# A change to a kernel

A Trainium2 kernel in raw Bass. Each change is traced through the code before it is run; then its result is given, and at the end why.

## The inputs

From the reference program:

~~~python
kernel_name = 'mk_decoder_postln_d1_seqx_r4_3bb6c2'
~~~

The reference program's inputs, by name, type and shape:

~~~text
x: float32 [8, 112, 256]
ctx_1024: float32 [8, 375, 256]
mask_Bx1xSxS2_ik1: int32 [8, 1, 112, 375]
L0_attn_Wq: float32 [256, 256]
L0_attn_bq: float32 [256]
L0_attn_Wk: float32 [2, 256, 256]
L0_attn_bk: float32 [2, 256]
L0_attn_Wv: float32 [2, 256, 256]
L0_attn_bv: float32 [2, 256]
L0_attn_Wo: float32 [256, 256]
L0_attn_bo: float32 [256]
L0_attn_ln_g: float32 [256]
L0_attn_ln_b: float32 [256]
L0_xattn_wq: float32 [256, 256]
L0_xattn_wk: float32 [256, 256]
L0_xattn_wv: float32 [256, 256]
L0_xattn_wo: float32 [256, 256]
L0_xattn_bq: float32 [256]
L0_xattn_bk: float32 [256]
L0_xattn_bv: float32 [256]
L0_xattn_bo: float32 [256]
L0_ffn_gate_w: float32 [8, 256]
L0_ffn_expert_bias: float32 [8]
L0_ffn_w_up: float32 [8, 352, 256]
L0_ffn_w_down: float32 [8, 256, 352]
L0_ffn_shared_w_up: float32 [352, 256]
L0_ffn_shared_w_down: float32 [256, 352]
~~~

## The kernel

This version passes the check below. Parts that the changes do not touch are left out, as marked.

~~~python
from contextlib import ExitStack
import numpy as np
import concourse.bass as bass
from concourse import mybir
F32 = mybir.dt.float32
BF16 = mybir.dt.bfloat16
F32R = mybir.dt.float32r
I32 = mybir.dt.int32
U32 = mybir.dt.uint32
ALU = mybir.AluOpType
ACT = mybir.ActivationFunctionType
AX = mybir.AxisListType
B, S, C = 8, 112, 256
T = 375
H, D = 16, 16
E, HID = 8, 352
P = 128
CT = C // P
KT, KP = 3, T // 3
TP = T + 1
HPT = P // D
HG = 4
NG = H // HG
UNITS = NG * KT
HT = 3
HLAST = HID - (HT - 1) * P
HIDP = HT * P
UP = 4
NUP = E * HT // UP
NPROJ = 5 * C
NQK = 3 * C
QKH = NQK // D
EPS = 1e-5
SHIFT = -20.0
MASKED = -1e30
NEWTON = 3
NSTEPS = 4 * NEWTON + 2
NROUTE, NSPLIT = 7, 4
MAGIC = float(0x5F3759DF)
C_ID, C_BLK, C_HM, C_TRI, C_END = 0, P, 2 * P, 2 * P + HPT, 2 * P + HPT + E * E
def program(nc, x_rows, x_cols, ctx_cols, mask_cols, consts, expert_pick, w_proj, b_proj, w_out1, b_out1, ln_g, ln_b,
            w_x, b_q2, b_k2, b_v2, b_out2, gate_w, expert_bias, w_up, w_down, sh_up, sh_down, out):
    with ExitStack() as ctx:
        def sb(name, shape, dt=F32):
            return ctx.enter_context(nc.sbuf_tensor(name, shape, dt))
        def two(name, shape, dt=F32):
            return [sb(f"{name}{n}", shape, dt) for n in range(2)]
        def bank(name):
            return ctx.enter_context(nc.psum_tensor(name, [P, 512], F32))
        def sem(name):
            return ctx.enter_context(nc.semaphore(name))
        def sems(name, n):
            return [sem(f"{name}{k}") for k in range(n)]
        cst = sb("cst", [P, C_END])
        ident = cst[:, C_ID:C_ID + P]
# ... lines 56 to 67 left out
        wkvh = sb("wkvh", [P, 2, CT, C], F32R)
        wkvl = sb("wkvl", [P, 2, CT, C], F32R)
        bq2 = sb("bq2", [P, CT])
        bk2 = sb("bk2", [P, CT])
# ... lines 72 to 121 left out
        qs = sb("qs", [P, CT, S])
        qh = sb("qh", [P, CT, S], F32R)
        ql = sb("ql", [P, CT, S])
        qzh = two("qzh", [P, CT, HPT, S], F32R)
        qzl = two("qzl", [P, CT, HPT, S], F32R)
        kTh = two("kTh", [P, CT, TP], F32R)
        kTl = two("kTl", [P, CT, TP], F32R)
        va = two("va", [KP, KT, H, 2 * D])
# ... lines 130 to 134 left out
        mv_x = [sb(f"mv_x{n}", [S, 2]) for n in range(3)]
        ve_x = [sb(f"ve_x{n}", [S, 1]) for n in range(3)]
        rs_x = [sb(f"rs_x{n}", [S, 1]) for n in range(3)]
        uc = [sb(f"uc{n}", [KP, HG, S]) for n in range(2)]
        pe_ = [sb(f"pe{n}", [KP, HG, S]) for n in range(3)]
        oT = sb("oT", [P, NG, S])
        rec = sb("rec", [S, H])
        ob = sb("ob", [S, C])
        obT = sb("obT", [P, CT, S])
        xb2 = sb("xb2", [S, C])
        z2 = xb2
# ... lines 146 to 169 left out
        pa0, pa1, pb, pv, pc, pd = bank("pa0"), bank("pa1"), bank("pb"), bank("pv"), bank("pc"), bank("pd")
        ps = [bank("ps0"), bank("ps1")]
# ... lines 172 to 182 left out
        a_proj, a_z = sems("a_proj", 3), sems("a_z", 3)
# ... lines 184 to 193 left out
        a_qz = sems("a_qz", CT)
        k_mm, k_hi, k_lo, v_mm, v_out = (
            sems("k_mm", CT), sems("k_hi", CT), sems("k_lo", CT), sems("v_mm", 2), sems("v_out", 2))
        b_score, b_clip, b_exp, b_pv = (
            sems("b_score", 2), sems("b_clip", 2), sems("b_exp", 2), sems("b_pv", 3))
        b_oT, b_otr, b_rec, b_o, b_obT, b_obTc, b_wo, b_xb = (
            sem("b_oT"), sem("b_otr"), sem("b_rec"), sem("b_o"), sem("b_obT"), sem("b_obTc"), sem("b_wo"),
            sem("b_xb"))
        c_x2T, c_x2Tc, c_gate, c_tanh = sem("c_x2T"), sem("c_x2Tc"), sem("c_gate"), sem("c_tanh")
        c_route = sem("c_route")
# ... lines 204 to 206 left out
        c_sup, c_srelu, c_ssq, c_down = sem("c_sup"), sem("c_srelu"), sem("c_ssq"), sem("c_down")
        def turns(n, k, ring=2):
            return UNITS // ring * (n - 1) + k // ring + 1
        def bodies(eng, body):
            for i in range(-1, 2):
                body(i // 2, i % 2, True, i >= 0, i >= 1, False, i)
            with eng.Fori(1, B // 2 - 1) as j:
                for off in range(2):
                    body(j, off, True, True, True, True, 2 + off)
            for i in range(B - 2, B + 2):
                body(i // 2, i % 2, i + 1 < B, i < B, i - 1 < B, True, i)
        def tiled(ap, n):
            return ap.rearrange("p (t s) -> p t s", t=n)
        block = ctx.enter_context(nc.Block())
        @block.sync
        def _(sp):
            def rows(ap, n):
                return ap.rearrange("(a n) -> a n", a=1).broadcast_to([S, n])
            def tiles(ap):
                return ap.rearrange("(t p) n -> p t n", p=P)
            def load(batch, p):
                sp.dma_start(xc[p], x_cols[batch]).then_inc(in_x[p], 16)
                sp.dma_start(xr[p][:, :], x_rows[batch]).then_inc(in_x[p], 16)
                sp.dma_start(cc[p][:, :, 0:T], ctx_cols[batch]).then_inc(in_c[p], 16)
                sp.dma_start(mraw[p][:, :, :], mask_cols[batch]).then_inc(in_c[p], 16)
            sp.dma_start(cst[:, :], consts).then_inc(l_const, 16)
            for k in range(3):
                lo, hi = 2 * C * k, min(2 * C * k + 2 * C, NPROJ)
                sp.dma_start(wp[:, :, lo:hi], tiles(w_proj)[:, :, lo:hi]).then_inc(l_proj[k], 16)
                if k == 0:
                    sp.dma_start(xc[0], x_cols[0]).then_inc(in_x[0], 16)
                    sp.dma_start(xr[0][:, :], x_rows[0]).then_inc(in_x[0], 16)
                    sp.dma_start(bp[:, :], rows(b_proj, NPROJ)).then_inc(l_bias, 16)
            sp.dma_start(cc[0][:, :, 0:T], ctx_cols[0]).then_inc(in_c[0], 16)
            sp.dma_start(mraw[0][:, :, :], mask_cols[0]).then_inc(in_c[0], 16)
            sp.dma_start(wkv, w_x[1:3].rearrange("w (t p) n -> p w t n", p=P)).then_inc(l_x, 16)
            for m, w in enumerate((0, 3)):
                sp.dma_start(wqo[:, m, :, :], tiles(w_x[w])).then_inc(l_x, 16)
            sp.dma_start(bq2[:, :], b_q2).then_inc(l_x, 16)
            sp.dma_start(bk2[:, :], b_k2).then_inc(l_x, 16)
            sp.dma_start(lng[:, :], ln_g).then_inc(l_out, 16)
            sp.dma_start(lnb[:, :], ln_b).then_inc(l_out, 16)
            sp.dma_start(bv2[:, :], b_v2).then_inc(l_out, 16)
            sp.dma_start(wo1[:, :, :], tiles(w_out1)).then_inc(l_out, 16)
            sp.dma_start(bo1[:, :], rows(b_out1, C)).then_inc(l_out, 16)
            sp.dma_start(bo2[:, :], rows(b_out2, C)).then_inc(l_out, 16)
            load(1, 1)
            sp.dma_start(gw[:, :, :], tiles(gate_w)).then_inc(l_shared, 16)
            sp.dma_start(eb[:, :], rows(expert_bias, E)).then_inc(l_shared, 16)
            sp.dma_start(pick[:, :, :], expert_pick).then_inc(l_shared, 16)
            sp.dma_start(su[:, :, 0:HID], tiles(sh_up)).then_inc(l_shared, 16)
            sp.dma_start(sd[:, :, :], tiles(sh_down[0:(HT - 1) * P, :])).then_inc(l_shared, 16)
            sp.dma_start(sdl[:, :], sh_down[(HT - 1) * P:HID, :]).then_inc(l_shared, 16)
            def body(j, off, has_f, has_a, has_b, has_c, i):
                p = off
                n = 2 * j + off
                if 1 <= i < B - 1:
                    q = 1 - p
                    sp.wait_ge(a_xh, n)
                    sp.wait_ge(a_xl, n)
                    sp.wait_ge(a_xb, n)
                    sp.wait_ge(a_ch, n)
                    sp.wait_ge(a_cl, n)
                    sp.wait_ge(a_mneg, n)
                    load(n + 1, q)
                if has_c:
                    sp.wait_ge(n_x[2], n - 1)
                    sp.dma_start(out[n - 2], yo[p][:, :]).then_inc(stored[p], 16)
            bodies(sp, body)
            for p in range(2):
                sp.wait_ge(stored[p], 16 * (B // 2 + 1))
        @block.gpsimd
        def _(pool):
# ... lines 280 to 286 left out
            def expert_up():
                for k in range(3):
                    pool.wait_ge(c_wh[k], 1)
                    pool.wait_ge(c_wl[k], 1)
                for t in range(CT):
                    pool.dma_start(wu[:, t, :, 0:HID], w_up.rearrange("e (t p) n -> t p e n", p=P)[t]).then_inc(l_moe, 16)
                nc.gpsimd.memset(wu[:, :, :, HID:HIDP], 0.0).then_inc(c_pad, 1)
                nc.gpsimd.memset(su[:, :, HID:HIDP], 0.0).then_inc(c_pad, 1)
            def expert_down():
                pool.wait_ge(c_kvh, 1)
                pool.wait_ge(c_kvl, 1)
                for t in range(HT - 1):
                    pool.dma_start(wd[:, t, :, :], w_down[:, t * P:(t + 1) * P, :].rearrange("e p n -> p e n")).then_inc(
                        l_moe, 16)
                pool.dma_start(wdl[:, :, :], w_down[:, (HT - 1) * P:HID, :].rearrange("e p n -> p e n")).then_inc(l_moe, 16)
            def rstd(s_in, s_out, ve, rs, n):
                pool.wait_ge(s_in, 3 * n)
                nc.gpsimd.tensor_tensor(rs[:, :], ve[:, :], neg_half[0:S, :], ALU.pow).then_inc(s_out, 1)
            def body(j, off, has_f, has_a, has_b, has_c, i):
# ... lines 306 to 351 left out
                if has_c:
                    pool.wait_ge(c_srelu, n - 1)
                    nc.gpsimd.tensor_tensor(hs2[:, :, :], hsr[:, :, :], hsr[:, :, :], ALU.mult).then_inc(c_ssq, 1)
                if has_f and i >= 0:
                    pool.wait_ge(a_xh, n + 2)
# ... lines 357 to 369 left out
                if has_c:
                    for u in range(NUP - 1):
                        pool.wait_ge(c_relu[u % 2], NUP // 2 * (n - 2) + u // 2 + 1)
                        nc.gpsimd.tensor_tensor(h2[u][:, :, :], hr[u % 2][:, :, :], hr[u % 2][:, :, :],
                                                ALU.mult).then_inc(c_sq[u % 2], 1)
                if has_a:
                    pool.wait_ge(a_qh, n + 1)
                    nc.gpsimd.tensor_tensor(
                        qzh[p][:, 1, :, :], qh[:, 1, :].bitcast(F32).unsqueeze(1).broadcast_to([P, HPT, S]),
                        head_mask.unsqueeze(2).broadcast_to([P, HPT, S]), ALU.mult)
                if has_c:
                    rstd(n_stat[2], n_rs[2], ve_x[2], rs_x[2], n - 1)
                if has_a:
                    pool.wait_ge(a_ql, n + 1)
                    nc.gpsimd.tensor_tensor(
                        qzl[p][:, 1, :, :], ql[:, 1, :].unsqueeze(1).broadcast_to([P, HPT, S]),
                        head_mask.unsqueeze(2).broadcast_to([P, HPT, S]), ALU.mult).then_inc(a_qz[1], 1)
            bodies(pool, body)
        @block.scalar
        def _(act):
            def narrow(dst, src, s_out):
                nc.scalar.copy(dst, src).then_inc(s_out, 1)
            for k in range(3):
                lo, hi = 2 * C * k, min(2 * C * k + 2 * C, NPROJ)
# ... lines 394 to 401 left out
            def body(j, off, has_f, has_a, has_b, has_c, i):
                p, q = off, 1 - off
                n = 2 * j + off
                def relu(u):
                    act.wait_ge(c_up[u % 2], NUP // 2 * (n - 2) + u // 2 + 1)
                    if u >= 2:
                        act.wait_ge(c_sq[u % 2], NUP // 2 * (n - 2) + u // 2)
                    nc.scalar.activation(hr[u % 2][:, :, :], tiled((pc, pb)[u % 2][:, 0:UP * S], UP),
                                         ACT.Relu).then_inc(c_relu[u % 2], 1)
                for k in range(UNITS):
                    if k == 0:
                        if has_c:
                            act.wait_ge(b_pv[(UNITS - 1) % 3], UNITS // 3 * (n - 1))
                            nc.scalar.copy(oT[:, :, :], tiled(pv[:, 0:NG * S], NG)).then_inc(b_oT, 1)
                    if has_a and k == 0:
                        act.wait_ge(a_y, n + 1)
                        nc.scalar.activation(ysq[:, :], y[:, :], ACT.Square, bias=one_col[0:S, :]).then_inc(a_sq, 1)
                    if has_a and k in (1, 2):
                        h = k - 1
                        act.wait_ge(k_mm[h], n + 1)
                        nc.scalar.activation(kTh[p][:, h, :], (pb, pc)[h][:, 0:TP], ACT.Identity,
                                             bias=bk2[:, h:h + 1]).then_inc(k_hi[h], 1)
                    if has_c and k == 1:
                        act.wait_ge(b_obT, n - 1)
                        nc.scalar.copy(obT[:, :, :], tiled(pd[:, 0:CT * S], CT)).then_inc(b_obTc, 1)
                    if has_a and k == 3:
                        act.wait_ge(v_mm[0], n + 1)
                        nc.scalar.copy(va[p][:, 0:2, :, 0:D],
                                       pb[0:KP, :].rearrange("p (t h d) -> p t h d", t=2, d=D)).then_inc(v_out[0], 1)
                    if has_c and k == 6:
                        act.wait_ge(c_sT, n - 1)
                        nc.scalar.copy(sT[:, :], pc[0:3 * E, 0:S // 2].bitcast(BF16)).then_inc(c_sTc, 1)
                    if has_b:
                        act.wait_ge(b_clip[k % 2], turns(n, k))
                        if k >= 3:
                            act.wait_ge(b_pv[k % 3], turns(n, k - 3, 3))
                        elif i >= 2:
                            act.wait_ge(b_pv[k % 3], UNITS // 3 * (n - 1))
                        nc.scalar.activation(pe_[k % 3][:, :, :], uc[k % 2][:, :, :], ACT.Exp,
                                             bias=shift_col[0:KP, :]).then_inc(b_exp[k % 2], 1)
                    if has_f and i >= 0 and k == 6:
                        act.wait_ge(in_x[q], 32 * (j + off + 1))
# ... lines 444 to 452 left out
                    if has_f and k == 11:
                        act.wait_ge(a_z[1], n + 2)
                        nc.scalar.activation(th[:, :], z[:, 0:NQK], ACT.Tanh, scale=0.5).then_inc(a_tanh, 1)
                    if has_c and k == 4:
                        act.wait_ge(c_x2T, n - 1)
                        nc.scalar.copy(x2T[:, :, :], tiled(pc[:, 0:CT * S], CT)).then_inc(c_x2Tc, 1)
                    if has_a and k == 4:
                        act.wait_ge(a_qT, n + 1)
                        nc.scalar.copy(qT1[:, :, :], tiled(pa0[:, 0:CT * S], CT)).then_inc(a_qTc, 1)
                    if has_a and k == 4:
                        act.wait_ge(v_mm[1], n + 1)
# ... lines 464 to 490 left out
        def _(dve):
# ... lines 492 to 506 left out
            def prepare():
                dve.wait_ge(l_out, 96)
                for t in range(CT):
                    nc.vector.tensor_scalar(wo1g[:, t, :], wo1[:, t, :], lng[:, t:t + 1], None, ALU.mult).then_inc(
                        c_wo, 1)
                for m, col in enumerate((lnb, bv2)):
                    nc.vector.tensor_copy(rep[:, m, :, :], col[:, :].unsqueeze(2).broadcast_to([P, CT, S])).then_inc(
                        c_rep, 1)
                nc.vector.tensor_copy(identb[:, :], ident).then_inc(c_id, 1)
                for p in range(2):
                    nc.vector.memset(yo[p][:, :], 0.0).then_inc(stored[p], 16)
            def statistics(m, src, n):
                dve.wait_ge(n_z[m], n + (m == 2))
                nc.vector.bn_stats(st_x[m][:, :], src[:, :]).then_inc(n_stat[m], 1)
                dve.wait_ge(n_stat[m], 3 * (n - 1) + 1)
                dve.nop(nofuse=True)
                nc.vector.bn_aggr(mv_x[m][:, :], st_x[m][:, :]).then_inc(n_stat[m], 1)
                dve.wait_ge(n_stat[m], 3 * (n - 1) + 2)
                nc.vector.tensor_scalar(ve_x[m][:, :], mv_x[m][:, 1:2], EPS, None, ALU.add).then_inc(n_stat[m], 1)
            def normalise(m, dst, src, n):
                dve.wait_ge(n_rs[m], n)
                nc.vector.tensor_scalar(dst[:, :], src[:, :], mv_x[m][:, 0:1], rs_x[m][:, 0:1], ALU.subtract,
                                        ALU.mult).then_inc(n_x[m], 1)
            def heads(ap):
                return ap.rearrange("p (h d) -> p h d", d=D)
            def over_d(ap):
                return ap.unsqueeze(2).broadcast_to([S, QKH, D])
            def body(j, off, has_f, has_a, has_b, has_c, i):
                p, q = off, 1 - off
                n = 2 * j + off
                def shifted(k):
                    lo, hi = 2 * C * k, min(2 * C * k + 2 * C, NPROJ)
                    dve.wait_ge(a_proj[k], n + 1 if k == 2 else n + 2)
                    if i == -1:
                        dve.wait_ge(l_bias, 16)
                    elif k == 0:
                        dve.wait_ge(a_states, n + 1)
                    nc.vector.tensor_tensor(z[:, lo:hi], (pa1, pa1, pa0)[k][0:S, 0:hi - lo], bp[:, lo:hi],
                                            ALU.add).then_inc(a_z[k], 1)
                for k in range(UNITS):
                    if has_a and k == 6:
                        dve.wait_ge(a_rs, n + 1)
                        nc.vector.tensor_scalar(on[:, :], pa0[0:S, 0:C], mv_a[:, 0:1], rs_a[:, 0:1], ALU.subtract,
                                                ALU.mult).then_inc(a_on, 1)
                    if has_b:
                        dve.wait_ge(b_score[k % 2], turns(n, k))
                        if k >= 2:
                            dve.wait_ge(b_exp[k % 2], turns(n, k - 2))
                        elif i >= 2:
                            dve.wait_ge(b_exp[k % 2], turns(n - 1, k - 2 + UNITS))
                        if k == 0:
                            dve.wait_ge(a_mk, n)
                        nc.vector.scalar_tensor_tensor(
                            out=uc[k % 2][:, :, :], in0=tiled(ps[k % 2][0:KP, 0:HG * S], HG),
                            scalar=-100.0, in1=mk[q][:, k % KT, :].unsqueeze(1).broadcast_to([KP, HG, S]),
                            op0=ALU.max, op1=ALU.min).then_inc(b_clip[k % 2], 1)
                    if has_c and k == 0:
                        dve.wait_ge(b_otr, n - 1)
                        packed = pd[0:S, :].rearrange("p (h d) -> p h d", d=2 * D)
                        nc.vector.reciprocal(rec[:, :], packed[:, :, D:D + 1].rearrange("p h a -> p (h a)")).then_inc(
                            b_rec, 1)
                        dve.wait_ge(b_rec, n - 1)
                        nc.vector.tensor_tensor(heads(ob[:, :]), packed[:, :, 0:D],
                                                rec[:, :].unsqueeze(2).broadcast_to([S, H, D]), ALU.mult).then_inc(
                                                    b_o, 1)
                    if has_a and k == 0:
                        dve.wait_ge(a_sq, n + 1)
                        nc.vector.tensor_reduce(ss[:, :], heads(ysq[:, :]), AX.X, ALU.add).then_inc(a_ss, 1)
                        dve.wait_ge(a_ss, n + 1)
                        nc.vector.tensor_scalar(ri[:, :], ss[:, :].bitcast(U32), 1, None,
                                                ALU.logical_shift_right).then_inc(a_newton, 1)
                        dve.wait_ge(a_newton, NSTEPS * n + 1)
                        nc.vector.tensor_scalar(rr[0][:, :].bitcast(U32), ri[:, :], -1.0, MAGIC, ALU.mult,
                                                ALU.add).then_inc(a_newton, 1)
                    if has_f and k == 8:
                        shifted(0)
                    if has_a and k == 9:
                        dve.wait_ge(in_c[p], 32 * (j + 1))
                        nc.vector.tensor_scalar(mk[p][:, :, :], mraw[p][:, :, :], 0.0, MASKED, ALU.is_equal,
                                                ALU.mult).then_inc(a_mneg, 1)
                        dve.wait_ge(a_mneg, n + 1)
                        nc.vector.tensor_scalar(mk[p][:, :, :], mk[p][:, :, :], 100.0, None, ALU.add).then_inc(a_mk, 1)
                    if has_f and k == 11:
                        shifted(1)
# ... lines 591 to 596 left out
                    if has_c and k == 2:
                        dve.wait_ge(b_wo, n - 1)
                        dve.wait_ge(b_xb, n - 1)
                        nc.vector.tensor_tensor(z2[:, :], pd[0:S, 0:C], xb2[:, :], ALU.add).then_inc(n_z[1], 1)
                        statistics(1, z2, n - 1)
                    if has_a and k in (1, 2):
                        h = k - 1
                        dve.wait_ge(k_hi[h], n + 1)
                        nc.vector.scalar_tensor_tensor(
                            out=kTl[p][:, h, :], in0=(pb, pc)[h][:, 0:TP], scalar=bk2[:, h:h + 1],
                            in1=kTh[p][:, h, :].bitcast(F32), op0=ALU.add, op1=ALU.subtract).then_inc(k_lo[h], 1)
                    if i == 0 and k == 2:
                        prepare()
                    if has_c and k == 3:
                        normalise(1, x2, z2, n - 1)
                    if has_a and k == 3:
                        dve.wait_ge(a_newton, NSTEPS * (n + 1))
                        nc.vector.tensor_tensor(nrm[:, :], ra[:, :], ss[:, :], ALU.mult).then_inc(a_nrm, 1)
                        dve.wait_ge(a_nrm, n + 1)
                        nc.vector.tensor_scalar(rb[:, :], nrm[:, :], 2e-6, None, ALU.add).then_inc(a_nrme, 1)
                        dve.wait_ge(a_nrme, n + 1)
                        nc.vector.reciprocal(rn[:, :], rb[:, :]).then_inc(a_rn, 1)
                        dve.wait_ge(a_rn, n + 1)
                        nc.vector.scalar_tensor_tensor(out=heads(yn[:, :]), in0=heads(y[:, :]), scalar=1.0,
                                                       in1=over_d(rn[:, :]), op0=ALU.add,
                                                       op1=ALU.mult).then_inc(a_yn, 1)
                    if has_a and k == 4:
                        dve.wait_ge(a_states, n + 1)
                        if i >= 1:
                            dve.wait_ge(a_out, n)
                        nc.vector.scalar_tensor_tensor(
                            out=st0[:, :, :], in0=tiled(pa1[:, 0:CT * P], CT),
                            scalar=1.0 / (S * S), in1=block_mask.unsqueeze(1).broadcast_to([P, CT, P]),
                            op0=ALU.mult, op1=ALU.mult).then_inc(a_st0, 1)
                        dve.wait_ge(a_st0, n + 1)
                        nc.vector.tensor_tensor(st[:, :, :], tiled(pa1[:, CT * P:2 * CT * P], CT),
# ... lines 633 to 670 left out
                    if has_c and k == 7:
                        for g in range(2):
# ... lines 673 to 678 left out
                            if has_a and g == 0:
                                dve.wait_ge(a_wo, n + 1)
                                dve.wait_ge(a_xb, n + 1)
                                nc.vector.tensor_tensor(z1[:, :], pa0[0:S, 0:C], xb1[:, :], ALU.add).then_inc(n_z[0], 1)
                                statistics(0, z1, n + 1)
                    if has_a and has_c and k == 7:
# ... lines 685 to 693 left out
                    if has_a and k == 10:
                        spread = head_mask.unsqueeze(2).broadcast_to([P, HPT, S])
                        dve.wait_ge(a_qh, n + 1)
                        nc.vector.tensor_tensor(ql[:, :, :], qs[:, :, :], qh[:, :, :].bitcast(F32),
                                                ALU.subtract).then_inc(a_ql, 1)
                        nc.vector.tensor_tensor(
                            qzh[p][:, 0, :, :], qh[:, 0, :].bitcast(F32).unsqueeze(1).broadcast_to([P, HPT, S]), spread,
                            ALU.mult)
                        dve.wait_ge(a_ql, n + 1)
                        nc.vector.tensor_tensor(
                            qzl[p][:, 0, :, :], ql[:, 0, :].unsqueeze(1).broadcast_to([P, HPT, S]), spread,
                            ALU.mult).then_inc(a_qz[0], 1)
                if has_c:
                    dve.wait_ge(c_down, n - 1)
                    nc.vector.tensor_tensor(z3[:, :], pd[0:S, 0:C], x2[:, :], ALU.add).then_inc(n_z[2], 1)
                    statistics(2, z3, n - 1)
                if has_f:
# ... lines 711 to 713 left out
                    nc.vector.scalar_tensor_tensor(out=y[:, :], in0=th[:, :], scalar=1.0, in1=z[:, 0:NQK],
                                                   op0=ALU.add, op1=ALU.mult).then_inc(a_y, 1)
                if has_c:
                    dve.wait_ge(stored[p], 16 * j)
# ... lines 718 to 720 left out
        def _(pe):
            pe.wait_ge(l_const, 16)
            pe.wait_ge(c_va, 2)
            def product(dst, lhs, rhs):
                for t in range(CT):
                    last = nc.tensor.matmul(dst, lhs(t), rhs(t), start=(t == 0), stop=(t == CT - 1))
                return last
            def product3(dst, lhs, lhs_low, rhs, rhs_low):
                for t in range(CT):
                    nc.tensor.matmul(dst, lhs(t), rhs(t), start=(t == 0), stop=False)
                    nc.tensor.matmul(dst, lhs(t), rhs_low(t), start=False, stop=False)
                    last = nc.tensor.matmul(dst, lhs_low(t), rhs(t), start=False, stop=(t == CT - 1))
                return last
            def turn(dst, src):
                for t in range(CT):
                    last = nc.tensor.transpose(dst[:, t * S:(t + 1) * S], src[:, t * P:(t + 1) * P], ident[0:S, 0:S])
                return last
            def biases():
                pe.wait_ge(l_out, 96)
                pe.wait_ge(c_rep, 2)
                for m in range(2):
                    for t in range(CT):
                        last = nc.tensor.matmul(pd[0:S, m * C:(m + 1) * C], rep[:, m, t, :],
                                                wo1[:, t, :] if m == 0 else wqo[:, 1, t, :], start=(t == 0),
                                                stop=(t == CT - 1))
                last.then_inc(c_bias_mm, 1)
            def body(j, off, has_f, has_a, has_b, has_c, i):
                p, q = off, 1 - off
                n = 2 * j + off
                def score(k):
                    g, kt = divmod(k, KT)
                    t, h0 = divmod(g * HG, HPT)
                    if k == 0:
                        pe.wait_ge(a_qz[0], n)
                        pe.wait_ge(k_lo[1], n)
                    if g * HG == HPT and kt == 0:
                        pe.wait_ge(a_qz[1], n)
                    if k >= 2:
                        pe.wait_ge(b_clip[k % 2], turns(n, k - 2))
                    elif i >= 2:
                        pe.wait_ge(b_clip[k % 2], turns(n - 1, k - 2 + UNITS))
                    dst = ps[k % 2][0:KP, 0:HG * S]
                    keys, keys_low = (x[q][:, t, kt * KP:(kt + 1) * KP] for x in (kTh, kTl))
                    query, query_low = (x[q][:, t, h0:h0 + HG, :] for x in (qzh, qzl))
                    nc.tensor.matmul(dst, keys, query, start=True, stop=False)
                    nc.tensor.matmul(dst, keys, query_low, start=False, stop=False)
                    nc.tensor.matmul(dst, keys_low, query, start=False, stop=True).then_inc(b_score[k % 2], 1)
                def weigh(k):
                    g, kt = divmod(k, KT)
                    pe.wait_ge(b_exp[k % 2], turns(n, k))
                    if k == 0:
                        pe.wait_ge(v_out[1], n)
                        if i >= 2:
                            pe.wait_ge(b_oT, n - 1)
                    for h in range(HG):
                        last = nc.tensor.matmul(pv[2 * D * h:2 * D * (h + 1), g * S:(g + 1) * S],
                                                va[q][:, kt, g * HG + h, :], pe_[k % 3][:, h, :],
                                                start=(kt == 0), stop=(kt == KT - 1))
                    last.then_inc(b_pv[k % 3], 1)
                def up(u):
                    if u < 2:
                        pe.wait_ge(c_xs[u], n - 1)
                    else:
                        pe.wait_ge(c_relu[u % 2], NUP // 2 * (n - 2) + u // 2)
                    for m in range(UP):
                        e, ht = divmod(u * UP + m, HT)
                        last = product((pc, pb)[u % 2][:, m * S:(m + 1) * S],
                                       lambda t: wu[:, t, e, ht * P:(ht + 1) * P], lambda t: xs[:, t, e, :])
                    last.then_inc(c_up[u % 2], 1)
                def down(u):
                    pe.wait_ge(c_sq[u % 2], NUP // 2 * (n - 2) + u // 2 + 1)
                    for m in range(UP):
                        e, ht = divmod(u * UP + m, HT)
                        lhs, rhs = h2[u][:, m, :], wd[:, ht % 2, e, :]
                        if ht == HT - 1:
                            lhs, rhs = h2[u][0:HLAST, m, :], wdl[:, e, :]
                        last = nc.tensor.matmul(pd[0:S, 0:C], lhs, rhs, start=False, stop=(u == NUP - 1 and m == UP - 1))
                    if u == NUP - 1:
                        last.then_inc(c_down, 1)
                def project(k):
                    lo, hi = 2 * C * k, min(2 * C * k + 2 * C, NPROJ)
                    if k == 0:
                        pe.wait_ge(a_xl, n + 2)
                    if k == 1 and i == -1:
                        pe.wait_ge(a_z[0], 1)
                    if i == (0 if k == 2 else -1):
                        pe.wait_ge(c_wl[k], 1)
                    elif k == 2:
                        pe.wait_ge(a_qs, n)
                    product3((pa1, pa1, pa0)[k][0:S, 0:hi - lo], lambda t: xch[:, t, :], lambda t: xcl[:, t, :],
                             lambda t: wph[:, t, lo:hi], lambda t: wpl[:, t, lo:hi]).then_inc(a_proj[k], 1)
                def keys(h):
                    if h == 0:
                        pe.wait_ge(a_cl, n + 1)
                        if i == 0:
                            pe.wait_ge(c_kvl, 1)
                        if i >= 1:
                            pe.wait_ge(v_out[1], n)
                    product3((pb, pc)[h][:, 0:TP], lambda t: wkvh[:, 0, t, h * P:(h + 1) * P],
                             lambda t: wkvl[:, 0, t, h * P:(h + 1) * P], lambda t: cch[:, t, :],
                             lambda t: ccl[:, t, :]).then_inc(k_mm[h], 1)
                def values(kts):
                    for m, kt in enumerate(kts):
                        last = product3(pb[0:KP, m * C:(m + 1) * C], lambda t: cch[:, t, kt * KP:(kt + 1) * KP],
                                        lambda t: ccl[:, t, kt * KP:(kt + 1) * KP], lambda t: wkvh[:, 1, t, :],
                                        lambda t: wkvl[:, 1, t, :])
                    return last
                for k in range(UNITS):
                    if has_b:
                        score(k)
                    if k == 0 and has_c:
                        pe.wait_ge(b_oT, n - 1)
                        pe.wait_ge(n_z[2], n - 1)
                        for g in range(NG):
                            last = nc.tensor.transpose(pd[0:S, g * P:(g + 1) * P], oT[:, g, :], ident)
                        last.then_inc(b_otr, 1)
                    if k == 0 and has_a:
                        project(2)
                    if k in (1, 2) and has_a:
                        keys(k - 1)
                    if k == 1 and has_c:
                        pe.wait_ge(b_o, n - 1)
                        turn(pd, ob).then_inc(b_obT, 1)
                    if has_b and k >= 2:
                        weigh(k - 2)
                    if k == 2:
                        if has_c:
                            pe.wait_ge(b_obTc, n - 1)
                            product(pd[0:S, 0:C], lambda t: obT[:, t, :], lambda t: wqo[:, 1, t, :]).then_inc(b_wo, 1)
                    if k == 3:
                        if has_a:
                            pe.wait_ge(k_lo[0], n + 1)
                            values((0, 1)).then_inc(v_mm[0], 1)
                    if k == 4:
                        if has_c:
                            pe.wait_ge(n_x[1], n - 1)
                            if has_a:
                                pe.wait_ge(k_lo[1], n + 1)
                            turn(pc, x2).then_inc(c_x2T, 1)
                        if has_a:
                            pe.wait_ge(v_out[0], n + 1)
                            values((2,)).then_inc(v_mm[1], 1)
                        if has_a:
                            pe.wait_ge(a_yn, n + 1)
                            pe.wait_ge(a_z[2], n + 1)
                            turn(pa0, yn).then_inc(a_qT, 1)
                            for m in range(2):
                                for t in range(CT):
                                    last = nc.tensor.matmul(
# ... lines 870 to 873 left out
                        if has_c:
# ... lines 875 to 878 left out
                            pe.wait_ge(c_x2Tc, n - 1)
                            product(pc[0:S, 0:E], lambda t: x2T[:, t, :], lambda t: gw[:, t, :]).then_inc(c_gate, 1)
                    if k == 5:
                        if has_a:
# ... lines 883 to 956 left out
def _consts():
    i = np.arange(P)
    c = np.zeros((P, C_END), np.float32)
    c[:, C_ID:C_ID + P] = i[:, None] == i[None, :]
    c[:, C_BLK:C_BLK + P] = (i[:, None] // D) == (i[None, :] // D)
    c[:, C_HM:C_HM + HPT] = (i[:, None] // D) == np.arange(HPT)[None, :]
    e = np.arange(E)
    c[:, C_TRI:C_TRI + E * E] = (e[None, :] < e[:, None]).reshape(1, E * E)
    return c
def kernel(**inputs):
# ... lines 967 to 970 left out
    def cols(v):
        v = np.swapaxes(v, -1, -2)
        return np.moveaxis(v.reshape(v.shape[:-2] + (CT, P, v.shape[-1])), -3, -2)
    def col(v):
        return v.reshape(CT, P).T
# ... lines 976 to 1008 left out
    for name, v in arrays.items():
        v = np.ascontiguousarray(v)
        feeds[f"in_{name}"] = v
        args.append(nc.dram_tensor(f"in_{name}", v.shape, mybir.dt.from_np(v.dtype), kind="ExternalInput").ap())
    args.append(nc.dram_tensor("out_0", (B, S, C), F32, kind="ExternalOutput").ap())
# ... lines 1014 to 1017 left out
~~~

## The check

Each version is built for the chip and then run in the instruction-level simulator with its race detector on. The run must end, and the outputs must be finite and agree with the reference within bounds. A version can fail by a data race, a semaphore race, a deadlock, NaN or inf, wrong values, a read of memory that it has not written, or a refusal by the build. The simulator fills memory that was never written with NaN and refuses most reads of bytes that still belong to an earlier tile.

## Change 1, to the kernel above

~~~diff
--- before.py
+++ after.py
@@ -32,10 +32,12 @@
 QKH = NQK // D
 EPS = 1e-5
 SHIFT = -20.0
+LOW, LIFT = -40.0, 80.0
+LOW_SUM = float(np.exp(LOW + SHIFT - 2))
 MASKED = -1e30
 NEWTON = 3
 NSTEPS = 4 * NEWTON + 2
-NROUTE, NSPLIT = 7, 4
+NROUTE, NSPLIT, NJOIN = 7, 4, 6
 MAGIC = float(0x5F3759DF)
 C_ID, C_BLK, C_HM, C_TRI, C_END = 0, P, 2 * P, 2 * P + HPT, 2 * P + HPT + E * E
 def program(nc, x_rows, x_cols, ctx_cols, mask_cols, consts, expert_pick, w_proj, b_proj, w_out1, b_out1, ln_g, ln_b,
@@ -122,8 +124,8 @@
         qs = sb("qs", [P, CT, S])
         qh = sb("qh", [P, CT, S], F32R)
         ql = sb("ql", [P, CT, S])
-        qzh = two("qzh", [P, CT, HPT, S], F32R)
-        qzl = two("qzl", [P, CT, HPT, S], F32R)
+        qzh = sb("qzh", [P, CT, HPT, S], F32R)
+        qzl = sb("qzl", [P, CT, HPT, S], F32R)
         kTh = two("kTh", [P, CT, TP], F32R)
         kTl = two("kTl", [P, CT, TP], F32R)
         va = two("va", [KP, KT, H, 2 * D])
@@ -135,10 +137,11 @@
         mv_x = [sb(f"mv_x{n}", [S, 2]) for n in range(3)]
         ve_x = [sb(f"ve_x{n}", [S, 1]) for n in range(3)]
         rs_x = [sb(f"rs_x{n}", [S, 1]) for n in range(3)]
-        uc = [sb(f"uc{n}", [KP, HG, S]) for n in range(2)]
-        pe_ = [sb(f"pe{n}", [KP, HG, S]) for n in range(3)]
-        oT = sb("oT", [P, NG, S])
+        uc = [sb(f"uc{n}", [KP, HG, 2, S]) for n in range(2)]
+        pe_ = [sb(f"pe{n}", [KP, HG, 2, S]) for n in range(3)]
+        oT = sb("oT", [P, NG, 2, S])
         rec = sb("rec", [S, H])
+        low = sb("low", [S, H])
         ob = sb("ob", [S, C])
         obT = sb("obT", [P, CT, S])
         xb2 = sb("xb2", [S, C])
@@ -194,10 +197,10 @@
         a_qz = sems("a_qz", CT)
         k_mm, k_hi, k_lo, v_mm, v_out = (
             sems("k_mm", CT), sems("k_hi", CT), sems("k_lo", CT), sems("v_mm", 2), sems("v_out", 2))
-        b_score, b_clip, b_exp, b_pv = (
-            sems("b_score", 2), sems("b_clip", 2), sems("b_exp", 2), sems("b_pv", 3))
-        b_oT, b_otr, b_rec, b_o, b_obT, b_obTc, b_wo, b_xb = (
-            sem("b_oT"), sem("b_otr"), sem("b_rec"), sem("b_o"), sem("b_obT"), sem("b_obTc"), sem("b_wo"),
+        b_score, b_clip, b_low, b_exp, b_pv = (
+            sems("b_score", 2), sems("b_clip", 2), sems("b_low", 2), sems("b_exp", 2), sems("b_pv", 3))
+        b_oT, b_otr, b_join, b_o, b_obT, b_obTc, b_wo, b_xb = (
+            sem("b_oT"), sem("b_otr"), sem("b_join"), sem("b_o"), sem("b_obT"), sem("b_obTc"), sem("b_wo"),
             sem("b_xb"))
         c_x2T, c_x2Tc, c_gate, c_tanh = sem("c_x2T"), sem("c_x2Tc"), sem("c_gate"), sem("c_tanh")
         c_route = sem("c_route")
@@ -217,6 +220,7 @@
                 body(i // 2, i % 2, i + 1 < B, i < B, i - 1 < B, True, i)
         def tiled(ap, n):
             return ap.rearrange("p (t s) -> p t s", t=n)
+        weighed = pv[:, 0:2 * S].rearrange("p (a s) -> p a s", a=2)
         block = ctx.enter_context(nc.Block())
         @block.sync
         def _(sp):
@@ -374,15 +378,17 @@
                                                 ALU.mult).then_inc(c_sq[u % 2], 1)
                 if has_a:
                     pool.wait_ge(a_qh, n + 1)
+                    if has_b:
+                        pool.wait_ge(b_score[(UNITS - 1) % 2], turns(n, UNITS - 1))
                     nc.gpsimd.tensor_tensor(
-                        qzh[p][:, 1, :, :], qh[:, 1, :].bitcast(F32).unsqueeze(1).broadcast_to([P, HPT, S]),
+                        qzh[:, 1, :, :], qh[:, 1, :].bitcast(F32).unsqueeze(1).broadcast_to([P, HPT, S]),
                         head_mask.unsqueeze(2).broadcast_to([P, HPT, S]), ALU.mult)
                 if has_c:
                     rstd(n_stat[2], n_rs[2], ve_x[2], rs_x[2], n - 1)
                 if has_a:
                     pool.wait_ge(a_ql, n + 1)
                     nc.gpsimd.tensor_tensor(
-                        qzl[p][:, 1, :, :], ql[:, 1, :].unsqueeze(1).broadcast_to([P, HPT, S]),
+                        qzl[:, 1, :, :], ql[:, 1, :].unsqueeze(1).broadcast_to([P, HPT, S]),
                         head_mask.unsqueeze(2).broadcast_to([P, HPT, S]), ALU.mult).then_inc(a_qz[1], 1)
             bodies(pool, body)
         @block.scalar
@@ -412,14 +418,14 @@
                     if k == 0:
                         if has_c:
                             act.wait_ge(b_pv[(UNITS - 1) % 3], UNITS // 3 * (n - 1))
-                            nc.scalar.copy(oT[:, :, :], tiled(pv[:, 0:NG * S], NG)).then_inc(b_oT, 1)
+                            nc.scalar.copy(oT[:, NG - 1, :, :], weighed[:, :, :]).then_inc(b_oT, 1)
                     if has_a and k == 0:
                         act.wait_ge(a_y, n + 1)
                         nc.scalar.activation(ysq[:, :], y[:, :], ACT.Square, bias=one_col[0:S, :]).then_inc(a_sq, 1)
                     if has_a and k in (1, 2):
                         h = k - 1
                         act.wait_ge(k_mm[h], n + 1)
-                        nc.scalar.activation(kTh[p][:, h, :], (pb, pc)[h][:, 0:TP], ACT.Identity,
+                        nc.scalar.activation(kTh[p][:, h, :], (pa1, pc)[h][:, 0:TP], ACT.Identity,
                                              bias=bk2[:, h:h + 1]).then_inc(k_hi[h], 1)
                     if has_c and k == 1:
                         act.wait_ge(b_obT, n - 1)
@@ -431,13 +437,19 @@
                     if has_c and k == 6:
                         act.wait_ge(c_sT, n - 1)
                         nc.scalar.copy(sT[:, :], pc[0:3 * E, 0:S // 2].bitcast(BF16)).then_inc(c_sTc, 1)
+                    if has_b and k % KT == 2 and k > KT:
+                        g = k // KT - 1
+                        act.wait_ge(b_pv[(KT * g + 2) % 3], turns(n, KT * g + 2, 3))
+                        if has_c and g == 0:
+                            act.wait_ge(b_otr, n - 1)
+                        nc.scalar.copy(oT[:, g, :, :], weighed[:, :, :]).then_inc(b_oT, 1)
                     if has_b:
-                        act.wait_ge(b_clip[k % 2], turns(n, k))
+                        act.wait_ge(b_low[k % 2], turns(n, k))
                         if k >= 3:
                             act.wait_ge(b_pv[k % 3], turns(n, k - 3, 3))
                         elif i >= 2:
                             act.wait_ge(b_pv[k % 3], UNITS // 3 * (n - 1))
-                        nc.scalar.activation(pe_[k % 3][:, :, :], uc[k % 2][:, :, :], ACT.Exp,
+                        nc.scalar.activation(pe_[k % 3][:, :, :, :], uc[k % 2][:, :, :, :], ACT.Exp,
                                              bias=shift_col[0:KP, :]).then_inc(b_exp[k % 2], 1)
                     if has_f and i >= 0 and k == 6:
                         act.wait_ge(in_x[q], 32 * (j + off + 1))
@@ -557,16 +569,31 @@
                         if k == 0:
                             dve.wait_ge(a_mk, n)
                         nc.vector.scalar_tensor_tensor(
-                            out=uc[k % 2][:, :, :], in0=tiled(ps[k % 2][0:KP, 0:HG * S], HG),
+                            out=uc[k % 2][:, :, 0, :], in0=tiled(ps[k % 2][0:KP, 0:HG * S], HG),
                             scalar=-100.0, in1=mk[q][:, k % KT, :].unsqueeze(1).broadcast_to([KP, HG, S]),
                             op0=ALU.max, op1=ALU.min).then_inc(b_clip[k % 2], 1)
+                        dve.wait_ge(b_clip[k % 2], turns(n, k))
+                        nc.vector.tensor_scalar(uc[k % 2][:, :, 1, :], uc[k % 2][:, :, 0, :], LOW, LIFT, ALU.min,
+                                                ALU.add).then_inc(b_low[k % 2], 1)
                     if has_c and k == 0:
                         dve.wait_ge(b_otr, n - 1)
-                        packed = pd[0:S, :].rearrange("p (h d) -> p h d", d=2 * D)
-                        nc.vector.reciprocal(rec[:, :], packed[:, :, D:D + 1].rearrange("p h a -> p (h a)")).then_inc(
-                            b_rec, 1)
-                        dve.wait_ge(b_rec, n - 1)
-                        nc.vector.tensor_tensor(heads(ob[:, :]), packed[:, :, 0:D],
+                        both = [bank[0:S, :].rearrange("p (h d) -> p h d", d=2 * D) for bank in (pd, pb)]
+                        sums = [x[:, :, D:D + 1].rearrange("p h a -> p (h a)") for x in both]
+                        nc.vector.tensor_scalar(low[:, :], sums[0], LOW_SUM, None, ALU.is_lt).then_inc(b_join, 1)
+                        dve.wait_ge(b_join, NJOIN * (n - 2) + 1)
+                        nc.vector.tensor_tensor(rec[:, :], sums[1], low[:, :], ALU.mult).then_inc(b_join, 1)
+                        dve.wait_ge(b_join, NJOIN * (n - 2) + 2)
+                        nc.vector.tensor_tensor(rec[:, :], rec[:, :], sums[0], ALU.add).then_inc(b_join, 1)
+                        nc.vector.tensor_tensor(heads(ob[:, :]), both[1][:, :, 0:D],
+                                                low[:, :].unsqueeze(2).broadcast_to([S, H, D]), ALU.mult).then_inc(
+                                                    b_join, 1)
+                        dve.wait_ge(b_join, NJOIN * (n - 2) + 3)
+                        nc.vector.reciprocal(rec[:, :], rec[:, :]).then_inc(b_join, 1)
+                        dve.wait_ge(b_join, NJOIN * (n - 2) + 4)
+                        nc.vector.tensor_tensor(heads(ob[:, :]), heads(ob[:, :]), both[0][:, :, 0:D],
+                                                ALU.add).then_inc(b_join, 1)
+                        dve.wait_ge(b_join, NJOIN * (n - 1))
+                        nc.vector.tensor_tensor(heads(ob[:, :]), heads(ob[:, :]),
                                                 rec[:, :].unsqueeze(2).broadcast_to([S, H, D]), ALU.mult).then_inc(
                                                     b_o, 1)
                     if has_a and k == 0:
@@ -603,7 +630,7 @@
                         h = k - 1
                         dve.wait_ge(k_hi[h], n + 1)
                         nc.vector.scalar_tensor_tensor(
-                            out=kTl[p][:, h, :], in0=(pb, pc)[h][:, 0:TP], scalar=bk2[:, h:h + 1],
+                            out=kTl[p][:, h, :], in0=(pa1, pc)[h][:, 0:TP], scalar=bk2[:, h:h + 1],
                             in1=kTh[p][:, h, :].bitcast(F32), op0=ALU.add, op1=ALU.subtract).then_inc(k_lo[h], 1)
                     if i == 0 and k == 2:
                         prepare()
@@ -697,11 +724,11 @@
                         nc.vector.tensor_tensor(ql[:, :, :], qs[:, :, :], qh[:, :, :].bitcast(F32),
                                                 ALU.subtract).then_inc(a_ql, 1)
                         nc.vector.tensor_tensor(
-                            qzh[p][:, 0, :, :], qh[:, 0, :].bitcast(F32).unsqueeze(1).broadcast_to([P, HPT, S]), spread,
+                            qzh[:, 0, :, :], qh[:, 0, :].bitcast(F32).unsqueeze(1).broadcast_to([P, HPT, S]), spread,
                             ALU.mult)
                         dve.wait_ge(a_ql, n + 1)
                         nc.vector.tensor_tensor(
-                            qzl[p][:, 0, :, :], ql[:, 0, :].unsqueeze(1).broadcast_to([P, HPT, S]), spread,
+                            qzl[:, 0, :, :], ql[:, 0, :].unsqueeze(1).broadcast_to([P, HPT, S]), spread,
                             ALU.mult).then_inc(a_qz[0], 1)
                 if has_c:
                     dve.wait_ge(c_down, n - 1)
@@ -761,7 +788,7 @@
                         pe.wait_ge(b_clip[k % 2], turns(n - 1, k - 2 + UNITS))
                     dst = ps[k % 2][0:KP, 0:HG * S]
                     keys, keys_low = (x[q][:, t, kt * KP:(kt + 1) * KP] for x in (kTh, kTl))
-                    query, query_low = (x[q][:, t, h0:h0 + HG, :] for x in (qzh, qzl))
+                    query, query_low = (x[:, t, h0:h0 + HG, :] for x in (qzh, qzl))
                     nc.tensor.matmul(dst, keys, query, start=True, stop=False)
                     nc.tensor.matmul(dst, keys, query_low, start=False, stop=False)
                     nc.tensor.matmul(dst, keys_low, query, start=False, stop=True).then_inc(b_score[k % 2], 1)
@@ -770,11 +797,11 @@
                     pe.wait_ge(b_exp[k % 2], turns(n, k))
                     if k == 0:
                         pe.wait_ge(v_out[1], n)
-                        if i >= 2:
-                            pe.wait_ge(b_oT, n - 1)
+                    if kt == 0 and (g >= 1 or i >= 2):
+                        pe.wait_ge(b_oT, NG * (n - 1) + g)
                     for h in range(HG):
-                        last = nc.tensor.matmul(pv[2 * D * h:2 * D * (h + 1), g * S:(g + 1) * S],
-                                                va[q][:, kt, g * HG + h, :], pe_[k % 3][:, h, :],
+                        last = nc.tensor.matmul(weighed[2 * D * h:2 * D * (h + 1), :, :],
+                                                va[q][:, kt, g * HG + h, :], pe_[k % 3][:, h, :, :],
                                                 start=(kt == 0), stop=(kt == KT - 1))
                     last.then_inc(b_pv[k % 3], 1)
                 def up(u):
@@ -814,9 +841,8 @@
                         pe.wait_ge(a_cl, n + 1)
                         if i == 0:
                             pe.wait_ge(c_kvl, 1)
-                        if i >= 1:
-                            pe.wait_ge(v_out[1], n)
-                    product3((pb, pc)[h][:, 0:TP], lambda t: wkvh[:, 0, t, h * P:(h + 1) * P],
+                        pe.wait_ge(a_z[1], n + 1)
+                    product3((pa1, pc)[h][:, 0:TP], lambda t: wkvh[:, 0, t, h * P:(h + 1) * P],
                              lambda t: wkvl[:, 0, t, h * P:(h + 1) * P], lambda t: cch[:, t, :],
                              lambda t: ccl[:, t, :]).then_inc(k_mm[h], 1)
                 def values(kts):
@@ -829,10 +855,13 @@
                     if has_b:
                         score(k)
                     if k == 0 and has_c:
-                        pe.wait_ge(b_oT, n - 1)
+                        pe.wait_ge(b_oT, NG * (n - 1))
                         pe.wait_ge(n_z[2], n - 1)
+                        if i <= B:
+                            pe.wait_ge(v_out[1], n)
                         for g in range(NG):
-                            last = nc.tensor.transpose(pd[0:S, g * P:(g + 1) * P], oT[:, g, :], ident)
+                            for a, bank in enumerate((pd, pb)):
+                                last = nc.tensor.transpose(bank[0:S, g * P:(g + 1) * P], oT[:, g, a, :], ident)
                         last.then_inc(b_otr, 1)
                     if k == 0 and has_a:
                         project(2)
@@ -849,7 +878,8 @@
                             product(pd[0:S, 0:C], lambda t: obT[:, t, :], lambda t: wqo[:, 1, t, :]).then_inc(b_wo, 1)
                     if k == 3:
                         if has_a:
-                            pe.wait_ge(k_lo[0], n + 1)
+                            if i == 1:
+                                pe.wait_ge(v_out[1], n)
                             values((0, 1)).then_inc(v_mm[0], 1)
                     if k == 4:
                         if has_c:
@@ -863,6 +893,7 @@
                         if has_a:
                             pe.wait_ge(a_yn, n + 1)
                             pe.wait_ge(a_z[2], n + 1)
+                            pe.wait_ge(k_lo[0], n + 1)
                             turn(pa0, yn).then_inc(a_qT, 1)
                             for m in range(2):
                                 for t in range(CT):
~~~

### Trace

1. The hunks in order.
- Constants: LOW, LIFT, LOW_SUM, NJOIN = 6.
- `qzh`, `qzl`: from two copies to one.
- `uc`, `pe_`, `oT` gain an axis of 2; new `low` [S, H].
- Semaphores: `b_low` (2) added, `b_join` in place of `b_rec`.
- `weighed` = `pv[:, 0:2*S]` seen as [P, 2, S].
- Pool: wait on `b_score[1]` before `qzh[:, 1]`.
- ACT: oT copied per group; `kTh` head 0 read from `pa1`; Exp waits `b_low`.
- DVE: clip writes half 0, a new op writes half 1; join of `pd` and `pb`; `kTl` head 0 from `pa1`.
- PE: weigh into `weighed`; keys(0) into `pa1` after `a_z[1]`; transposes into `pd` and `pb`; waits moved at k 3 and 4.

2. Space. Freed per partition: 2 × 2·8·112·4 = 14336 bytes. Added: uc 2·1792, pe_ 3·1792, oT 1792, low 64, in all 10816. The total falls. Semaphores grow by two; the total is partly hidden.

3. Single `qzh`: can DVE overwrite t=0 while a score reads it? Scores 0..5 use t=0 and 6..11 use t=1, from `divmod(g * HG, HPT)`. DVE writes `qzh[:, 0]` at k=10, after `dve.wait_ge(b_score[k % 2], turns(n, k))` for k=10. The Trainium skill's TensorE page says matmuls start and complete in program order, so scores 0..5 are over. Score 11 may run, on the other half.

4. Pool writes half 1 after `b_score[1]` ≥ 6(n-1)+5+1 = 6n, which is score 11 of this body. With n=0 `has_b` is false and nobody reads. Next body's score(0) waits `a_qz[0]`, and score(6) `a_qz[1]`, both ≥ n. Could Pool's wait close a cycle? Score 11 needs clip 9; Pool's output after this point is `n_rs[2]` and `a_qz[1]`. The printed part of the body shows no PE wait on them before the next body.

5. Clip pair. `uc[.., 0, :]` is written, `dve.wait_ge(b_clip...)` covers the same-engine read, `b_low` follows. ACT waits `b_low` turns(n, k). WAR on `uc` remains under `b_exp` of k-2, which follows the wider Exp. The ps bank is read only by the first op, so PE's `b_clip` wait still suffices.

6. Weigh shapes: output 32 partitions × 2 × 112 = 224 fp32, one bank; rhs [125, 2, 112]. Each h starts at 0, 32, 64 or 96, one quadrant each, so `start=(kt == 0)` clears only its own quadrant.

7. `b_oT` counts. Body n=1: ACT copies at k=5, 8, 11 (g=0, 1, 2), counts 1, 2, 3. PE weigh(3) waits 1, weigh(6) 2, weigh(9) 3. Body 2: the k=0 copy gives 4; transposes wait NG·1 = 4; weigh(0) waits 4. Body 9 (B+1): copy gives 32, transposes wait 4·8 = 32. Copy g waits `b_pv[2]` ≥ 4(n-1)+g+1, exactly weigh(3g+2). At k=0 it waits 4(n-1), the last group. All agree.

8. oT WAR: the g=0 copy waits `b_otr` n-1, and g=1, 2 follow on ACT. The slot NG-1 is written at next k=0, after the same `b_otr` was passed in the body before. Body 2 has no earlier reader.

9. Does the per-group copy deadlock? At ACT k=5 the copy's wait equals the one Exp already had: `b_pv[5 % 3]`, weigh(2), PE k=4, ahead of PE's k==4 block. New is that PE weigh(3) at k=5 needs ACT past its k=4 work. The printed k=4 waits (`c_x2T`, `a_qT`, `v_mm[1]`) are all issued by PE at k=4. Likewise weigh(6) needs ACT past k=7 and weigh(9) past k=10. There the relu, up and down placement is left out; no printed line forms a cycle, and this stays open.

10. `pb` as transpose target at k=0. Earlier users: values((2,)) of body n-1, closed by `v_out[1]` ≥ n; body 9 skips it because body 8 has no `has_a`, and the count stops at 8. The odd up/relu of the previous body: `n_z[2]` ≥ n-1 follows `c_down`, after the c_sq chain and so after relu. Clear.

11. Next writer of `pb`: values((0,1)) at PE k=3. Its `k_lo[0]` wait went. PE passed `b_o` ≥ n-1 at k=1, incremented after every DVE read of pb. Body 1 has no c phase, so `if i == 1: pe.wait_ge(v_out[1], n)` stands in. Body 0 has no previous user printed.

12. keys(0) in `pa1`. Previous use: project(1), read by shifted(1). `a_z[1]` ≥ n+1: body -1 gives 1, which body 0 wants; body n-1 gives n+1. The st0/st reads of body n-1 come earlier on DVE. The next printed use is DVE's st0 read of `pa1`, whose matmuls are half hidden after the k=4 turn; the new `pe.wait_ge(k_lo[0], n + 1)` stands before the turn. `k_lo[0]` comes from DVE k=1 after ACT's `k_hi[0]`, so both readers are finished and no cycle appears. Hidden uses of pa1 cannot be ruled on.

13. Join arithmetic. Increments: low 1, product 2, sum 3, ob product 4, reciprocal 5, ob sum 6: NJOIN. Body 2 base is 0. The readers wait 1, 2, 3, 4 and 6. The ob product reads `low`, covered by wait 1. The Trainium skill's VectorE page warns that a same-engine read needs a semaphore; each has one. Every op has at most one PSUM input, as the PSUM page requires.

14. Values. Half 1 is exp(min(x, -40) + 60). `low` is set when sum0 < e^-62, so each term has x < -42 and the min is inert; half 1 is then e^80 times half 0, for numerator and sum alike. If unset, half 0 alone is used. A masked -1e30 stays so huge that Exp gives 0. The largest half-1 term is e^20, of half 0 e^80: finite. At x = -100 half 1 gives e^-40 where half 0 underflows.

15. Names: `bank` is rebound inside PE's body and a comprehension only, after all banks were made. `b_rec` has no printed use left.

16. Weighing: no printed line yields a fault. The riskiest access is the transpose into `pb`, closed by `v_out[1]`, `n_z[2]` and, on the far side, `b_o`. The residual risk is a wait cycle among the hidden relu/up lines against the new `b_oT` waits. The forecast is a pass.

Verdict before the run: it passes the check (chance of passing: 79 in 100).

### Result

The version passed the check.

## Why change 1 passed

A near version failed with a data race:

~~~text
PsumBankConflict: PSUM bank conflict (core 0): Activation READ(pv) and the earlier PE WRITE(pv) both use PSUM bank 3, partitions 0-31, and nothing orders them: the earlier instruction is PE instruction #155 and engine Activation is only synchronized with PE instructions through #147.
Prior Instruction I-2924 :  PE Matmult wait:S[b_exp1]>=2 out=[dt.float32@pv_set+224:[[512, 32], [1, 224]]] in=[dt.float32@pe0_set:[[896, 125], [1, 224]], dt.float32@va0_set+128:[[1536, 125], [1, 32]]] start_tensor_calc=True stop_tensor_calc=False tile_size=(128, 32) tile_position=(0, 0) 
[cut]
~~~

From that version to this one:

~~~diff
--- before.py
+++ after.py
@@ -221,6 +221,5 @@
         def tiled(ap, n):
             return ap.rearrange("p (t s) -> p t s", t=n)
-        def weighed(g):
-            return pv[:, (g % 2) * 2 * S:(g % 2 + 1) * 2 * S].rearrange("p (a s) -> p a s", a=2)
+        weighed = pv[:, 0:2 * S].rearrange("p (a s) -> p a s", a=2)
         block = ctx.enter_context(nc.Block())
         @block.sync
@@ -420,5 +419,5 @@
                         if has_c:
                             act.wait_ge(b_pv[(UNITS - 1) % 3], UNITS // 3 * (n - 1))
-                            nc.scalar.copy(oT[:, NG - 1, :, :], weighed(NG - 1)).then_inc(b_oT, 1)
+                            nc.scalar.copy(oT[:, NG - 1, :, :], weighed[:, :, :]).then_inc(b_oT, 1)
                     if has_a and k == 0:
                         act.wait_ge(a_y, n + 1)
@@ -444,5 +443,5 @@
                         if has_c and g == 0:
                             act.wait_ge(b_otr, n - 1)
-                        nc.scalar.copy(oT[:, g, :, :], weighed(g)).then_inc(b_oT, 1)
+                        nc.scalar.copy(oT[:, g, :, :], weighed[:, :, :]).then_inc(b_oT, 1)
                     if has_b:
                         act.wait_ge(b_low[k % 2], turns(n, k))
@@ -799,10 +798,8 @@
                     if k == 0:
                         pe.wait_ge(v_out[1], n)
-                    if kt == 0 and g >= 2:
-                        pe.wait_ge(b_oT, NG * (n - 1) + g - 1)
-                    elif kt == 0 and i >= 2:
-                        pe.wait_ge(b_oT, NG * (n - 2) + g + 3)
+                    if kt == 0 and (g >= 1 or i >= 2):
+                        pe.wait_ge(b_oT, NG * (n - 1) + g)
                     for h in range(HG):
-                        last = nc.tensor.matmul(weighed(g)[2 * D * h:2 * D * (h + 1)],
+                        last = nc.tensor.matmul(weighed[2 * D * h:2 * D * (h + 1), :, :],
                                                 va[q][:, kt, g * HG + h, :], pe_[k % 3][:, h, :, :],
                                                 start=(kt == 0), stop=(kt == KT - 1))
~~~

The easiest place to break is `pv`: ACT now evacuates each head group while PE is ready to start the next. In this version every group uses `weighed`, and `if kt == 0 and (g >= 1 or i >= 2): pe.wait_ge(b_oT, NG * (n - 1) + g)` holds each group's first matmul until the previous copy is done. In body 1, weigh(3) waits for `b_oT` ≥ 1, which the g=0 copy gives after `b_pv[2]` ≥ 1.

The near version alternated two column halves of `pv`. Its waits began at `g >= 2`, or at `i >= 2` for the rest, so weigh(3) of body 1 had none on `b_oT`. I-2924 fits it exactly: `S[b_exp1]>=2`, `pv_set+224`, `pe0_set`, `va0_set+128` (head 4) mean k=3, g=1, h=0. The Activation READ is likely the g=0 copy at k=5. The columns are disjoint, but the message counts bank 3, partitions 0-31. The Trainium skill's PSUM page agrees: two engines collide per bank × quadrant, whatever the columns. On a chip (not run) that race could raise `PSUM_COLLISION` and corrupt the read.

The trace in hindsight. The forecast was right. Step 7 decided it: its counts 1, 2, 3 and then 4 for `b_oT`, matched to weigh(3), weigh(6), weigh(9) and the next weigh(0), recount correctly, and step 6 puts the 224 columns in one bank. 

Step 16 ranked the transpose into `pb` as the riskiest access, while the near run failed on `pv`; step 7 had already closed that place. Step 9 left the hidden relu/up/down order open, step 4 leaned on the printed part of the Pool body, and step 12 left hidden uses of `pa1` open. The pass settles these for the simulator only.

To carry over. When a PSUM accumulator is evacuated per group instead of once per batch, check that the next group's first matmul waits for the previous copy whenever both touch one bank and quadrant, even at disjoint columns, and run the first batch by hand, where a wait guarded by the loop index may be missing.
